# A change to a kernel

A Trainium2 kernel in raw Bass. Each change is traced through the code before it is run; then its result is given, and at the end why.

## The inputs

From the reference program:

~~~python
kernel_name = 'mk_early_fusion_embed_d1_tok_img768_r4_4c2aba'
~~~

The reference program's inputs, by name, type and shape:

~~~text
x: float32 [16, 3, 112, 112]
x_txt: int32 [16, 128]
L0_tok_W: float32 [192, 768]
L0_tok_b: float32 [192]
L0_txt_color_W: float32 [4, 64]
L0_txt_shape_W: float32 [4, 64]
L0_txt_quantity_W: float32 [4, 64]
L0_txt_special_W: float32 [6, 192]
L0_attn_w_qkv: float32 [576, 192]
L0_attn_w_out: float32 [192, 192]
L0_attn_b_out: float32 [192]
L0_ffn_w1: float32 [192, 96]
L0_ffn_b1: float32 [96]
L0_ffn_w2: float32 [96, 8]
L0_ffn_b2: float32 [8]
L0_ffn_down_w: float32 [8, 192, 256]
L0_ffn_down_b: float32 [8, 256]
L0_ffn_up_w: float32 [8, 256, 192]
L0_ffn_gamma: float32 [192]
L0_ffn_beta: float32 [192]
~~~

## The kernel

This version passes the check below. Parts that the changes do not touch are left out, as marked.

~~~python
from contextlib import ExitStack
import numpy as np
import concourse.bass as bass
from concourse import mybir
F32 = mybir.dt.float32
BF16 = mybir.dt.bfloat16
I32 = mybir.dt.int32
ALU = mybir.AluOpType
ACT = mybir.ActivationFunctionType
AX_X = mybir.AxisListType.X
B = 16
NI, NT = 49, 128
N = NI + NT
T = B * N
C = 192
CP = C // 2
H, D = 12, 16
# ... lines 18 to 21 left out
E, ED = 8, 256
LN_EPS = 1e-5
GATE_EPS = 1e-8
BLK = 472
NBLK = T // BLK
TT = 118
SUB = BLK // TT
TPAD = T + 16
QW = 192
REST = N - 128
PW = 64 + REST
UNITS = 3
PAIRS = H // 2
NPAIR = B * PAIRS
PER = 2 * PAIRS
# ... lines 37 to 45 left out
def wait(eng, sem, value):
    if not (isinstance(value, int) and value <= 0):
        eng.wait_ge(sem, value)
# ... lines 49 to 55 left out
def build(nc, a, out):
    with ExitStack() as ctx:
        def sb(name, shape, dt=F32):
            return ctx.enter_context(nc.sbuf_tensor(name, shape, dt))
        def sem(name):
            return ctx.enter_context(nc.semaphore(name))
        bank = [ctx.enter_context(nc.psum_tensor(f"bank{i}", [128, 512], F32)) for i in range(8)]
        parts_dram = nc.dram_tensor("qk_parts", (3, 2 * C, TPAD), BF16).ap()
        hT = sb("hT", [CP, 2, T])
        hn = sb("hn", [CP, 2, TPAD])
        w_tok = sb("w_tok", [128, KP, C])
        b_tok = sb("b_tok", [CP, 2])
# ... lines 68 to 74 stand in the diff
        qk_scale = sb("qk_scale", [128, 3])
        w_v = sb("w_v", [CP, 2, C])
        w_o = sb("w_o", [128, GROUPS, C])
        b_o = sb("b_o", [CP, 2])
        ident = sb("ident", [128, 128])
# ... lines 80 to 87 stand in the diff
        b2 = sb("b2", [TT, E])
        earlier = sb("earlier", [TT, E, E])
        down_b = sb("down_b", [128, 2 * E])
        gamma = sb("gamma", [TT, C])
        beta = sb("beta", [TT, C])
# ... lines 93 to 99 stand in the diff
            v = area[0:shape[0], at:at + words]
            if dt is not F32:
                v = v.bitcast(dt)
            names = ["x", "y", "z"][:len(shape) - 1]
            if len(names) > 1:
                v = v.rearrange(f"p ({' '.join(names)}) -> p {' '.join(names)}",
                                **dict(zip(names[1:], shape[2:])))
            return v, at + words
# ... lines 108 to 111 left out
        for u in range(2):
            q_st[u], o = carve(area_a, o, [128, H, QW], BF16)
            k_st[u], o = carve(area_a, o, [128, H, N], BF16)
        part, o = [None] * 2, 0
        rest = [None] * 2
        for u in range(2):
            part[u], o = carve(area_b, o, [128, 9, BLK], BF16)
# ... lines 119 to 139 stand in the diff
        neg_max = [sb(f"neg_max{u}", [128, UNITS]) for u in range(2)]
        e1 = [sb(f"e1_{u}", [128, UNITS, N]) for u in range(2)]
        sum1 = [sb(f"sum1_{u}", [128, UNITS]) for u in range(2)]
        rsum1 = [sb(f"rsum1_{u}", [128, UNITS]) for u in range(2)]
        att = [sb(f"att{u}", [128, ATW]) for u in range(2)]
# ... lines 145 to 156 stand in the diff
        rank = sb("rank", [TT, NTILE, E])
        shifted = sb("shifted", [TT, NTILE, E])
        expl = sb("expl", [TT, NTILE, E])
        kept = sb("kept", [TT, NTILE, E])
        sum_k = sb("sum_k", [TT, NTILE])
        sum_e = sb("sum_e", [TT, NTILE])
        gate = sb("gate", [TT, NTILE, E])
        gate_b = sb("gate_b", [TT, SUB, E])
        stats = sb("stats", [TT, SUB, 6])
        mv = sb("mv", [TT, SUB, 2])
        rstd_y = sb("rstd_y", [TT, SUB])
        vy = sb("vy", [TT, SUB])
        patch_in, text_in, const_in = sem("patch_in"), sem("text_in"), sem("const_in")
        expert_w_in = sem("expert_w_in")
# ... lines 171 to 178 stand in the diff
        hnb_in = [sem(f"hnb_in{u}") for u in range(2)]
# ... lines 180 to 191 stand in the diff
        IMG_BLKS, IMG_N = 2, NPATCH // 2
        TXT_BLKS, TXT_B = 4, 4
        def batches_before(tokens):
            return -(-tokens // N)
        def blk(t, n, width=BLK):
            return t[:, :, bass.ds(n * BLK, width)]
        CONSTS = 25
        @block.sync
        def _(sp):
            def load(dst, src, s):
                sp.dma_start(dst, src).then_inc(s, 16)
            load(w_tok[:], a["w_tok"], patch_in)
            load(b_tok[:], a["b_tok"], patch_in)
            for k in range(KP):
                load(x_patch[:, k, :], a["x_patch"][:, k, :], patch_in)
            load(tok_i, a["tokens"].partition_broadcast(VOC), text_in)
            for i in range(4):
                load(table[16 * i:16 * i + 16, 0:64], a["color"][i, :].partition_broadcast(16), text_in)
            for i in range(16):
                load(table[4 * i:4 * i + 4, 64:128], a["shape"][i % 4, :].partition_broadcast(4), text_in)
                load(table[4 * i:4 * i + 4, 128:C], a["quantity"], text_in)
# ... lines 213 to 222 stand in the diff
            load(gamma[:], a["gamma"].partition_broadcast(TT), const_in)
            load(beta[:], a["beta"].partition_broadcast(TT), const_in)
            sp.wait_ge(preset, 1)
            for t in range(9):
                load(parts_dram[t // 3, 128 * (t % 3):128 * (t % 3) + 128, T:TPAD], zero[:], pad_stored)
            for n in range(NBLK):
                sp.wait_ge(part_c, 3 * n + 3)
# ... lines 230 to 232 left out
            sp.wait_ge(hn_done, NBLK)
            for u in range(2):
                sp.wait_ge(parts_stored[u], 48 * NBLK // 2)
            sp.wait_ge(pad_stored, 16 * 9)
            sp.wait_ge(embed_txt, 2 * TXT_BLKS)
            sp.wait_ge(embed_img, 2 * IMG_BLKS)
            def loads(it, first, last):
                for u in range(2):
                    tok = it * (2 * N) + u * N
                    wait(sp, v_mm, 2 * it + u - 1)
                    wait(sp, s_mm, PER * it + PAIRS * (u - 1))
                    load(hn_b[u][:], hn[:, :, bass.ds(tok, QW)], hnb_in[u])
                    for s in range(8):
                        rows = slice(16 * s, 16 * s + 16)
                        load(q_st[u][rows], parts_dram[Q_PART[s], 0:C, bass.ds(tok, QW)]
                             .rearrange("(h d) n -> d h n", d=D), stack_in[u])
                        load(k_st[u][rows], parts_dram[K_PART[s], C:2 * C, bass.ds(tok, N)]
                             .rearrange("(h d) n -> d h n", d=D), stack_in[u])
                if first:
# ... lines 252 to 273 stand in the diff
            mm, tp = nc.tensor.matmul, nc.tensor.transpose
            pe.wait_ge(patch_in, 16 * (2 + KP))
            for i in range(IMG_BLKS):
                for m in range(2):
                    for k in range(KP):
                        last = mm(bank[2 * i + m][0:CP, 0:IMG_N], w_tok[:, k, CP * m:CP * m + CP],
                                  x_patch[:, k, IMG_N * i:IMG_N * (i + 1)], start=(k == 0), stop=(k == KP - 1))
                    last.then_inc(embed_mm, 1)
            pe.wait_ge(text_in, 16 * (1 + 4 + 32 + 3))
            pe.wait_ge(onehot_done, 1)
            for i in range(TXT_BLKS):
                for m in range(2):
# ... lines 286 to 288 left out
                    mm(bank[4 + q % 3][0:CP, 0:512], table[:, CP * m:CP * m + CP],
                       onehot[:, 512 * i:512 * i + 512], start=True, stop=True).then_inc(embed_mm, 1)
            def norm(base, n):
                for u in range(2):
                    if base:
                        pe.wait_ge(h_added, batches_before((n + u + 1) * BLK))
# ... lines 295 to 311 stand in the diff
                    pe.wait_ge(hn_done, n + u + 1)
                    for t in range(3):
                        q = 3 * (n + u) + t
                        if q >= 3:
                            pe.wait_ge(rest_a, q - 2)
                        for c in range(2):
                            last = mm(bank[4 + t][:, 0:BLK], w_qk[:, c, 128 * t:128 * t + 128],
                                      hn[:, c, (n + u) * BLK:(n + u + 1) * BLK], start=(c == 0), stop=(c == 1))
                        last.then_inc(qk_mm, 1)
            def attention(it, first, last_it):
                def live(k, unit=1):
                    return (not first or k >= 0) and (not last_it or k < PER // unit)
                def scores(k):
# ... lines 325 to 327 left out
                    wait(pe, exp1_a, PER * it + k - 1)
# ... lines 329 to 333 left out
                    wait(pe, exp1_b, PER * it + k)
                    for e in range(2):
                        last = mm(bank[2][64 * e:64 * e + 64, 0:N], q_st[u][:, h + e, 128:QW],
                                  k_st[u][:, h + e, :], start=True, stop=True)
                    last.then_inc(s_mm, 1)
                def transposes(k):
                    pe.wait_ge(att_done, PER * it + k + 1)
                    wait(pe, exp2_done, PER * it + k)
# ... lines 342 to 348 left out
                    tp(bank[4][:, 0:128], t[:, 128:256], ident[:]).then_inc(tr_mm, 1)
                def values(k):
                    h, u, j = 2 * (k % PAIRS), k // PAIRS % 2, 2 * (k % 2)
                    pe.wait_ge(exp2_done, PER * it + k + 1)
                    if k % 2 == 0:
                        wait(pe, o_out, PER // 2 * it + k // 2)
                    if k % PAIRS == 0:
                        pe.wait_ge(v_out, 2 * it + k // PAIRS + 1)
# ... lines 357 to 359 left out
                    mm(o[:, 0:N], v_hi[u][0:REST, h // 2, :], hi[0:REST, 0:N], start=False, stop=True)
                    o = bank[5][32 * j + 32:32 * j + 64, :]
                    for dst, at in ((slice(0, 128), 128 + PW), (slice(128, N), 192)):
                        w = dst.stop - dst.start
                        mm(o[:, dst], v_lo[u][:, h + 1, :], lo[:, at:at + w], start=True, stop=False)
                        last = mm(o[:, dst], v_hi[u][64:PW, h // 2, :], hi[64:PW, dst],
                                  start=False, stop=True)
# ... lines 367 to 374 stand in the diff
                    wait(pe, h_added, 2 * it + b - 2)
                    halves = w_v[:, :, :].rearrange("p c (i e d) -> p c e i d", e=2, d=D)
                    for c in range(2):
                        mm(bank[7][:, 0:C], hn_b[u][:, c, 0:128], w_v[:, c, :], start=(c == 0), stop=(c == 1))
                    for e in range(2):
                        for c in range(2):
                            last = mm(bank[7][64 * e:64 * e + 64, C:C + CP], hn_b[u][:, c, 128:QW],
                                      halves[:, c, e], start=(c == 0), stop=(c == 1))
                    last.then_inc(v_mm, 1)
                def out_proj(b):
                    pe.wait_ge(onorm_done, PER // 2 * it + GROUPS * b + GROUPS)
                    pe.wait_ge(v_out, 2 * it + (min(b + 3, 2) if last_it else b + 3))
                    wait(pe, h_added, 2 * it + b)
                    for m in range(2):
                        for g in range(GROUPS):
                            last = mm(bank[7][0:CP, N * m:N * m + N], w_o[:, g, CP * m:CP * m + CP],
                                      o_norm[b % 2][:, g, :], start=(g == 0), stop=(g == GROUPS - 1))
                    last.then_inc(proj_mm, 1)
                for s in pair_steps(first, last_it):
                    if first and s == -2:
                        v_proj(0)
                    if live(s + 2):
                        scores(s + 2)
                    if live(s):
                        transposes(s)
                    if live(s - 1):
# ... lines 401 to 406 stand in the diff
                        out_proj((s - 10) // PAIRS)
            looped(pe, attention)
            for n in range(0, NBLK, 2):
                norm(NBLK, n)
                for u in range(2):
                    pe.wait_ge(hn_done, NBLK + n + u + 1)
                    for c in range(2):
                        last = mm(bank[4 + u][0:CP, 0:BLK], w1[:, c, :], hn[:, c, (n + u) * BLK:(n + u + 1) * BLK],
                                  start=(c == 0), stop=(c == 1))
                    last.then_inc(g1_mm, 1)
                for u in range(2):
                    pe.wait_ge(g1_done, n + u + 1)
                    wait(pe, logit_done, n + u)
                    for s in range(SUB):
                        last = mm(bank[6][0:TT, E * s:E * s + E], g1[u][:, TT * s:TT * s + TT], w2[:],
                                  start=True, stop=True)
                    last.then_inc(logit_mm, 1)
            pe.wait_ge(expert_w_in, 32)
            pe.wait_ge(logit_done, NBLK)
            def experts(i, first):
                def down(e):
                    for half in range(2):
                        q = 2 * e + half
                        if not (first and q < 4):
                            pe.wait_ge(z_done, 2 * E * i + q - 3)
                        for c in range(2):
                            last = mm(bank[q % 4][:, 0:BLK], w_down[:, c, ED * e + 128 * half:][:, 0:128],
                                      hn[:, c, bass.ds(i * BLK, BLK)], start=(c == 0), stop=(c == 1))
# ... lines 435 to 443 stand in the diff
                        for half in range(2):
                            last = mm(bank[4 + 2 * (e % 2) + s // 2][0:TT, C * (s % 2):C * (s % 2) + C],
                                      z[e % 2][:, half, TT * s:TT * s + TT], w_up[:, 2 * e + half, :],
# ... lines 447 to 460 stand in the diff
                    up(e)
            experts(0, True)
            with pe.Fori(1, NBLK, 1) as i:
                experts(i, False)
        @block.scalar
        def _(act):
            fn = nc.scalar.activation
            act.wait_ge(patch_in, 16 * (2 + KP))
            for i in range(IMG_BLKS):
                for m in range(2):
                    act.wait_ge(embed_mm, 2 * i + m + 1)
                    dst = hT[:, m, i * 8 * N:(i + 1) * 8 * N].rearrange("p (b n) -> p b n", n=N)[:, :, 0:NI]
# ... lines 473 to 485 stand in the diff
                    if n >= 2:
                        act.wait_ge(parts_stored[u], 24 * n)
                    for t in range(3):
                        q = 3 * (n + u) + t
                        act.wait_ge(qk_mm, q + 1)
                        fn(part[u][:, t, :], bank[4 + t][:, 0:BLK], ACT.Copy,
                           scale=qk_scale[:, t:t + 1]).then_inc(part_a, 1)
                        act.wait_ge(rest_a, q + 1)
                        fn(part[u][:, 3 + t, :], rest[u][:, t, :], ACT.Copy).then_inc(part_b, 1)
            def attention(it, first, last_it):
                def live(k, unit=1):
                    return (not first or k >= 0) and (not last_it or k < PER // unit)
                def exp1(k):
                    act.wait_ge(max_done, PER * it + k + 1)
                    src = [bank[k % 2][:, 0:N], bank[k % 2][:, N:2 * N], bank[2][:, 0:N]]
                    for w in (2, 0, 1):
                        ins = fn(e1[k % 2][:, w, :], src[w], ACT.Exp, bias=neg_max[k % 2][:, w:w + 1],
                                 accum_out=sum1[k % 2][:, w:w + 1])
                        if w == 2:
                            ins.then_inc(exp1_b, 1)
                    ins.then_inc(exp1_a, 1)
                def exp2(k):
                    act.wait_ge(tr_mm, PER * it + k + 1)
                    wait(act, pv_mm, PER * it + k - 1)
                    fn(p_lo[k % 2][:], bank[3][:, 0:T0W], ACT.Exp)
                    fn(p_hi[k % 2][:], bank[4][:, 0:N], ACT.Exp).then_inc(exp2_done, 1)
                def out_raw(g):
# ... lines 513 to 522 stand in the diff
                    fn(v_hi[b % 2][:, :, 0:D], bank[7][:, C:C + CP].rearrange("p (h d) -> p h d", d=D),
                       ACT.Copy).then_inc(v_out, 1)
                for s in pair_steps(first, last_it):
                    if first and s == -1:
# ... lines 527 to 534 stand in the diff
                        exp2(s - 1)
# ... lines 536 to 541 stand in the diff
                    act.wait_ge(g1_mm, n + u + 1)
                    fn(g1[u][:], bank[4 + u][0:CP, 0:BLK], ACT.Gelu, bias=b1[:]).then_inc(g1_done, 1)
            act.wait_ge(route_dve, 1)
            fn(expl[:], shifted[:], ACT.Exp).then_inc(route_exp, 1)
            def experts(i, first):
                for e in range(E):
                    for half in range(2):
                        act.wait_ge(down_mm, 2 * E * i + 2 * e + half + 1)
                        if half == 0 and not (first and e < 2):
# ... lines 551 to 562 stand in the diff
        @block.vector
        def _(dve):
            v = nc.vector
            v.memset(hn[:, :, T:TPAD], 0.0)
            for u in range(2):
# ... lines 568 to 573 stand in the diff
                .then_inc(onehot_done, 1)
            for i in range(TXT_BLKS):
                for m in range(2):
                    q = 2 * i + m
                    dve.wait_ge(embed_mm, 2 * IMG_BLKS + q + 1)
                    dst = hT[:, m, i * TXT_B * N:(i + 1) * TXT_B * N].rearrange("p (b n) -> p b n", n=N)[:, :, NI:N]
                    v.scalar_tensor_tensor(
# ... lines 581 to 599 stand in the diff
                for t in range(3):
                    dve.wait_ge(part_a, 3 * n + t + 1)
                    if n >= 2 and t == 0:
                        dve.wait_ge(part_c, 3 * (n - 1))
                    v.scalar_tensor_tensor(
# ... lines 605 to 611 stand in the diff
                def live(k, unit=1):
                    return (not first or k >= 0) and (not last_it or k < PER // unit)
                def maxima(k):
                    dve.wait_ge(s_mm, PER * it + k + 1)
# ... lines 616 to 619 left out
                def normalise(k):
                    dve.wait_ge(exp1_a, PER * it + k + 1)
                    v.reciprocal(rsum1[k % 2][:], sum1[k % 2][:]).then_inc(rsum_done, 1)
                    wait(dve, tr_mm, PER * it + k - 1)
                    dve.wait_ge(rsum_done, PER * it + k + 1)
                    for w, (at, mask) in enumerate(((0, mask_a), (AT1, mask_r), (AT2, mask_b))):
                        ins = v.scalar_tensor_tensor(
# ... lines 627 to 636 stand in the diff
                        h = hT[:, m, bass.ds(it * (2 * N) + b * N, N)]
                        ins = v.scalar_tensor_tensor(out=h, in0=bank[7][0:CP, N * m:N * m + N],
                                                     scalar=b_o[:, m:m + 1], in1=h, op0=ALU.add, op1=ALU.add)
                    ins.then_inc(h_added, 1)
# ... lines 641 to 646 stand in the diff
                        normalise(s)
                    if (s - 11) % PAIRS == 0 and live((s - 11) // PAIRS, PAIRS):
                        add_out((s - 11) // PAIRS)
            looped(dve, attention)
            def logits(n):
                dve.wait_ge(logit_mm, n + 1)
# ... lines 653 to 663 stand in the diff
            of_e = logit[:].unsqueeze(3).to_broadcast([TT, NTILE, E, E])
            of_j = logit[:].unsqueeze(2).to_broadcast([TT, NTILE, E, E])
            flat = [TT, NTILE, E * E]
# ... lines 667 to 670 left out
            v.tensor_tensor(shifted[:], logit[:], top[:].unsqueeze(2).to_broadcast([TT, NTILE, E]),
                            ALU.subtract).then_inc(route_dve, 1)
# ... lines 673 to 675 left out
            v.tensor_tensor(ge, ge, tri, ALU.mult).then_inc(fin_dve, 1)
# ... lines 677 to 679 left out
            v.tensor_reduce(rank[:], cmp_gt[:], AX_X, ALU.add).then_inc(fin_dve, 1)
            dve.wait_ge(fin_dve, 6)
            dve.wait_ge(route_exp, 1)
            v.scalar_tensor_tensor(out=kept[:].rearrange("p t e -> p (t e)"), in0=rank[:].rearrange("p t e -> p (t e)"),
                                   scalar=1.5, in1=expl[:].rearrange("p t e -> p (t e)"),
                                   op0=ALU.is_lt, op1=ALU.mult).then_inc(fin_dve, 1)
            v.tensor_reduce(sum_e[:], expl[:], AX_X, ALU.add).then_inc(fin_dve, 1)
            dve.wait_ge(fin_dve, 7)
            v.tensor_reduce(sum_k[:], kept[:], AX_X, ALU.add).then_inc(fin_dve, 1)
            dve.wait_ge(fin_dve, 9)
            v.scalar_tensor_tensor(out=sum_k[:], in0=sum_e[:], scalar=GATE_EPS, in1=sum_k[:],
                                   op0=ALU.mult, op1=ALU.add).then_inc(fin_dve, 1)
            dve.wait_ge(fin_dve, 10)
            v.reciprocal(sum_e[:], sum_k[:]).then_inc(fin_dve, 1)
            dve.wait_ge(fin_dve, 11)
            v.tensor_tensor(gate[:], kept[:], sum_e[:].unsqueeze(2).to_broadcast([TT, NTILE, E]),
                            ALU.mult).then_inc(fin_dve, 1)
# ... lines 697 to 716 stand in the diff
                    ins = v.bn_stats(stats[:, s, :], acc[:, s, :])
                ins.then_inc(fin_dve, 1)
                dve.wait_ge(fin_dve, 13 + 3 * i)
                dve.sem_inc(stats_seen, 1)
                for s in range(SUB):
                    ins = v.bn_aggr(mv[:, s, :], stats[:, s, :])
                ins.then_inc(mv_done, 1)
                dve.wait_ge(rstdy_done, i + 1)
                dve.wait_ge(mv_done, i + 1)
                for s in range(SUB):
                    ins = v.tensor_scalar(acc[:, s, :], acc[:, s, :], mv[:, s, 0:1], rstd_y[:, s:s + 1],
                                          ALU.subtract, ALU.mult)
                ins.then_inc(fin_dve, 1)
                dve.wait_ge(fin_dve, 14 + 3 * i)
# ... lines 731 to 739 stand in the diff
        @block.gpsimd
        def _(pool):
# ... lines 742 to 751 stand in the diff
                    for t in range(3):
                        pool.wait_ge(part_b, 3 * (n + u) + t + 1)
                        g.tensor_tensor(part[u][:, 6 + t, :], rest[u][:, t, :], part[u][:, 3 + t, :],
# ... lines 755 to 772 stand in the diff
                g.tensor_tensor(rstd_y[:], vy[:], neg_half[0:TT, :].to_broadcast([TT, SUB]), ALU.pow)\
                    .then_inc(rstdy_done, 1)
            experts(0, True)
            with pool.Fori(1, NBLK, 1) as i:
                experts(i, False)
def constants():
    f = np.float32
    q = np.arange(128)
    k = np.arange(N)
    def mask(rows):
        return np.where((rows % NUM)[:, None] == (k % NUM)[None, :], f(0.5), f(1.0)).astype(f)
    pos = np.arange(NT, dtype=f)[:, None]
    inv = np.exp(-(np.arange(0, C, 2, dtype=f) / f(C)) * f(np.log(10000.0))).astype(f)
    ang = (pos * inv).astype(f)
    pe = np.stack([np.sin(ang), np.cos(ang)], axis=-1).reshape(NT, C).astype(f)
    scale = np.where(np.arange(2 * C) < C, f(D) ** f(-0.5), f(1.0)).astype(f)
    e = np.arange(E)
# ... lines 790 to 797 stand in the diff
        "ident": np.eye(128, dtype=f),
# ... lines 799 to 805 stand in the diff
    import concourse.bacc as bacc
    from concourse.bass_utils import run_bass_kernel_spmd
    i = {k: np.asarray(v) for k, v in inputs.items()}
    def chunks(w):
        return w.reshape(2, CP, -1).transpose(1, 0, 2)
    w_o = np.zeros((4, 32, GROUPS, C), np.float32)
    w_o[:, :D] = i["L0_attn_w_out"].T.reshape(GROUPS, 4, D, C).transpose(1, 2, 0, 3)
# ... lines 813 to 837 left out
~~~

## The check

Each version is built for the chip and then run in the instruction-level simulator with its race detector on. The run must end, and the outputs must be finite and agree with the reference within bounds. A version can fail by a data race, a semaphore race, a deadlock, NaN or inf, wrong values, a read of memory that it has not written, or a refusal by the build. The simulator fills memory that was never written with NaN and refuses most reads of bytes that still belong to an earlier tile. The race detector takes semaphore waits and drains, with what follows from them, as order. Queue order serves between TensorE's matmuls and transposes, except in the row-tile case below; on another engine it does not order a compute instruction's write after an earlier compute instruction's read, whatever the distance. It also counts as data races, when nothing orders them, two engines on one PSUM bank and 32-partition quadrant, reads included; two matmuls from different row tiles of one tiling mode into one bank and quadrant; and two Pool instructions in which different Q7 cores both read or both write the same 16 partitions, the cores being counted from each operand's start partition. A wait on an engine's compute instruction covers its earlier compute instructions. Most reads of SBUF or PSUM bytes last written under another tensor's name are refused, padding included.

## Change 1, to the kernel above

~~~diff
--- before.py
+++ after.py
@@ -68,7 +68,6 @@
         table = sb("table", [VOC, C])
         iota = sb("iota", [VOC, 1])
         pe_sb = sb("pe_sb", [CP, 2, NT])
-        mean_w = sb("mean_w", [CP, CP])
         neg_half = sb("neg_half", [128, 1])
         eps = sb("eps", [TT, 1])
         w_qk = sb("w_qk", [CP, 2, 2 * C])
@@ -80,8 +79,6 @@
         mask_a = sb("mask_a", [128, N])
         mask_r = sb("mask_r", [128, N])
         mask_b = sb("mask_b", [128, N])
-        sel = sb("sel", [128, 128])
-        neg_one = sb("neg_one", [128, 1])
         w1 = sb("w1", [CP, 2, CP])
         b1 = sb("b1", [CP, 1])
         w2 = sb("w2", [CP, E])
@@ -93,7 +90,7 @@
         zero = sb("zero", [128, 16], BF16)
         area_a = sb("area_a", [128, 8960])
         area_b = sb("area_b", [128, 7168])
-        area_c = sb("area_c", [128, 6080])
+        area_c = sb("area_c", [128, 7264])
         def carve(area, at, shape, dt=F32):
             n = int(np.prod(shape[1:]))
             words = n if dt is not BF16 else n // 2
@@ -119,21 +116,18 @@
             rest[u], o = carve(area_b, o, [128, 3, BLK])
         w_down, o = carve(area_b, 0, [CP, 2, E * ED])
         w_up, o = carve(area_b, o, [128, 2 * E, C])
-        xc, sq, var_eps, rstd, o = [None] * 2, [None] * 2, [None] * 2, [None] * 2, 0
-        for u in range(2):
-            xc[u], o = carve(area_c, o, [CP, 2, BLK])
-            sq[u], o = carve(area_c, o, [CP, 2, BLK])
-            var_eps[u], o = carve(area_c, o, [CP, BLK])
-            rstd[u], o = carve(area_c, o, [CP, BLK])
-        z, o = [None] * 2, 0
+        NTILE = NBLK * SUB
+        h2b, o = carve(area_a, 0, [TT, NTILE, C])
+        xn, o = carve(area_c, 0, [TT, NTILE, C])
+        z = [None] * 2
         for u in range(2):
             z[u], o = carve(area_c, o, [128, 2, BLK])
-        xb_n, o = carve(area_c, o, [CP, 2, BLK])
-        xb_h, o = carve(area_c, o, [CP, 2, BLK])
         acc, o = carve(area_c, o, [TT, SUB, C])
-        h2b, o = carve(area_c, o, [TT, SUB, C])
         y_out = sb("y_out", [TT, SUB, C])
-        h2t = sb("h2t", [TT, SUB, C])
+        n_stats = sb("n_stats", [TT, NTILE, 6])
+        n_mv = sb("n_mv", [TT, NTILE, 2])
+        n_var = sb("n_var", [TT, NTILE])
+        n_rstd = sb("n_rstd", [TT, NTILE])
         hn_b = [sb(f"hn_b{u}", [CP, 2, QW]) for u in range(2)]
         v_lo = [sb(f"v_lo{u}", [128, H, 2 * D]) for u in range(2)]
         v_hi = [sb(f"v_hi{u}", [128, PAIRS, 2 * D]) for u in range(2)]
@@ -145,12 +139,11 @@
         p_lo = [sb(f"p_lo{u}", [128, T0W]) for u in range(2)]
         p_hi = [sb(f"p_hi{u}", [128, N]) for u in range(2)]
         o_raw = [sb(f"o_raw{u}", [128, N]) for u in range(2)]
-        sum2 = sb("sum2", [128, N])
-        rsum2 = sb("rsum2", [128, N])
+        rsum2 = sb("rsum2", [128, 2, 4])
+        rsum2_rep = sb("rsum2_rep", [128, 2, 4, 2 * D])
         o_norm = [sb(f"o_norm{u}", [128, GROUPS, N]) for u in range(2)]
         g1 = [sb(f"g1_{u}", [CP, BLK]) for u in range(2)]
         logit = sb("logit", [TT, NBLK * SUB, E])
-        NTILE = NBLK * SUB
         cmp_ge = sb("cmp_ge", [TT, NTILE, E, E])
         cmp_gt = sb("cmp_gt", [TT, NTILE, E, E])
         top = sb("top", [TT, NTILE])
@@ -171,8 +164,9 @@
         preset = sem("preset")
         onehot_done, embed_mm, embed_img, embed_txt = (sem(n) for n in
             ("onehot_done", "embed_mm", "embed_img", "embed_txt"))
-        mean_mm, centred, squared, var_mm, var_out, rstd_done, hn_done = (sem(n) for n in
-            ("mean_mm", "centred", "squared", "var_mm", "var_out", "rstd_done", "hn_done"))
+        h_tp, n_stat, n_mv_done, n_var_done, n_rstd_done, xn_done, xn_tp, hn_done, h2_out, h2b_done = (
+            sem(n) for n in ("h_tp", "n_stat", "n_mv_done", "n_var_done", "n_rstd_done", "xn_done", "xn_tp",
+                             "hn_done", "h2_out", "h2b_done"))
         qk_mm, part_a, rest_a, part_b, part_c, pad_stored = (sem(n) for n in
             ("qk_mm", "part_a", "rest_a", "part_b", "part_c", "pad_stored"))
         parts_stored = [sem(f"parts_stored{u}") for u in range(2)]
@@ -180,12 +174,12 @@
         stack_in = [sem(f"stack_in{u}") for u in range(2)]
         s_mm, max_done, exp1_b, exp1_a, rsum_done, att_done, tr_mm, exp2_done, pv_mm = (sem(n) for n in
             ("s_mm", "max_done", "exp1_b", "exp1_a", "rsum_done", "att_done", "tr_mm", "exp2_done", "pv_mm"))
-        v_mm, v_out, o_out, sum2_mm, sum2_out, rsum2_done, onorm_done, proj_mm, h_added = (sem(n) for n in
-            ("v_mm", "v_out", "o_out", "sum2_mm", "sum2_out", "rsum2_done", "onorm_done", "proj_mm", "h_added"))
+        v_mm, v_out, o_out, sum2_tp, rsum2_done, rep_done, rsum2_tp, onorm_done, proj_mm, h_added = (sem(n) for n in
+            ("v_mm", "v_out", "o_out", "sum2_tp", "rsum2_done", "rep_done", "rsum2_tp", "onorm_done", "proj_mm", "h_added"))
         g1_mm, g1_done, logit_mm, logit_done, route_dve, route_exp = (sem(n) for n in
             ("g1_mm", "g1_done", "logit_mm", "logit_done", "route_dve", "route_exp"))
-        down_mm, z_done, up_mm, acc_done, xb_in, trx_mm, xn_out, h2_out, h2b_done = (sem(n) for n in
-            ("down_mm", "z_done", "up_mm", "acc_done", "xb_in", "trx_mm", "xn_out", "h2_out", "h2b_done"))
+        down_mm, z_done, up_mm, acc_done = (sem(n) for n in
+            ("down_mm", "z_done", "up_mm", "acc_done"))
         gate_cp, fin_dve, stats_seen, mv_done, vy_done, rstdy_done, y_done, y_stored = (sem(n) for n in
             ("gate_cp", "fin_dve", "stats_seen", "mv_done", "vy_done", "rstdy_done", "y_done", "y_stored"))
         block = ctx.enter_context(nc.Block())
@@ -213,10 +207,10 @@
             load(table[64:VOC, :], a["special"], text_in)
             load(iota[:], a["iota"], text_in)
             load(pe_sb[:], a["pe"], text_in)
-            for dst, name in ((mean_w, "mean_w"), (neg_half, "neg_half"), (eps, "eps"), (w_qk, "w_qk"),
+            for dst, name in ((neg_half, "neg_half"), (eps, "eps"), (w_qk, "w_qk"),
                               (qk_scale, "qk_scale"), (w_v, "w_v"), (w_o, "w_o"), (b_o, "b_o"),
                               (ident, "ident"), (mask_a, "mask_a"), (mask_b, "mask_b"), (mask_r, "mask_r"),
-                              (sel, "sel"), (neg_one, "neg_one"), (w1, "w1"),
+                              (w1, "w1"),
                               (b1, "b1"), (w2, "w2"), (earlier, "earlier"), (down_b, "down_b")):
                 load(dst[:], a[name], const_in)
             load(b2[:], a["b2"].partition_broadcast(TT), const_in)
@@ -252,22 +246,12 @@
                     load(w_down, a["w_down"], expert_w_in)
                     load(w_up, a["w_up"], expert_w_in)
             looped(sp, loads)
-            sp.wait_ge(hn_done, 2 * NBLK)
-            sp.wait_ge(logit_mm, NBLK)
-            def load_xb(i):
-                wait(sp, trx_mm, 2 * i)
-                load(xb_n, blk(hn, i), xb_in)
-                load(xb_h, blk(hT, i), xb_in)
             out_v = out.rearrange("(t p) c -> p t c", p=TT)
-            load_xb(0)
-            with sp.Fori(0, NBLK - 1, 1) as i:
-                sp.wait_ge(trx_mm, 2 * i + 2)
-                load(xb_n, blk(hn, i + 1), xb_in)
-                load(xb_h, blk(hT, i + 1), xb_in)
+            sp.wait_ge(y_done, 1)
+            sp.dma_start(out_v[:, 0:SUB, :], y_out[:]).then_inc(y_stored, 16)
+            with sp.Fori(1, NBLK, 1) as i:
                 sp.wait_ge(y_done, i + 1)
                 sp.dma_start(out_v[:, bass.ds(i * SUB, SUB), :], y_out[:]).then_inc(y_stored, 16)
-            sp.wait_ge(y_done, NBLK)
-            sp.dma_start(out_v[:, (NBLK - 1) * SUB:, :], y_out[:]).then_inc(y_stored, 16)
             sp.wait_ge(y_stored, 16 * NBLK)
         @block.tensor
         def _(pe):
@@ -295,17 +279,22 @@
                     else:
                         pe.wait_ge(embed_img, 2 * IMG_BLKS)
                         pe.wait_ge(embed_txt, 2 * TXT_BLKS)
-                    for c in range(2):
-                        last = mm(bank[u][0:CP, 0:BLK], mean_w[:], hT[:, c, (n + u) * BLK:(n + u + 1) * BLK],
-                                  start=(c == 0), stop=(c == 1))
-                    last.then_inc(mean_mm, 1)
-                for u in range(2):
-                    pe.wait_ge(squared, base + n + u + 1)
-                    for c in range(2):
-                        last = mm(bank[2 + u][0:CP, 0:BLK], mean_w[:], sq[u][:, c, :],
-                                  start=(c == 0), stop=(c == 1))
-                    last.then_inc(var_mm, 1)
-            pe.wait_ge(const_in, 16 * 22)
+                    for s in range(SUB):
+                        t = SUB * (n + u) + s
+                        for c in range(2):
+                            last = tp(bank[2 * u + s // 2][0:TT, C * (s % 2) + CP * c:][:, 0:CP],
+                                      hT[:, c, TT * t:TT * t + TT], ident[0:CP, 0:CP])
+                    last.then_inc(h_tp, 1)
+                for u in range(2):
+                    pe.wait_ge(xn_done, base + n + u + 1)
+                    if base:
+                        pe.wait_ge(h2_out, n + u + 1)
+                    for s in range(SUB):
+                        for c in range(2):
+                            last = tp(bank[2 * u + c][0:CP, TT * s:TT * s + TT],
+                                      xn[:, SUB * (n + u) + s, CP * c:CP * c + CP], ident[0:TT, 0:TT])
+                    last.then_inc(xn_tp, 1)
+            pe.wait_ge(const_in, 16 * 19)
             for n in range(0, NBLK, 2):
                 norm(0, n)
                 for u in range(2):
@@ -367,8 +356,14 @@
                     last.then_inc(pv_mm, 1)
                 def sums(g):
                     pe.wait_ge(o_out, PER // 2 * it + g + 1)
-                    wait(pe, sum2_out, PER // 2 * it + g)
-                    mm(bank[6][:, 0:N], sel[:], o_raw[g % 2][:], start=True, stop=True).then_inc(sum2_mm, 1)
+                    wait(pe, onorm_done, PER // 2 * it + g)
+                    tp(bank[6][:, 0:128], o_raw[g % 2][:, 0:128], ident[:])
+                    tp(bank[6][0:REST, 128:256], o_raw[g % 2][:, 128:N], ident[:]).then_inc(sum2_tp, 1)
+                def sums_back(g):
+                    pe.wait_ge(rep_done, PER // 2 * it + g + 1)
+                    rep = rsum2_rep[:].rearrange("p c j d -> p c (j d)")
+                    tp(bank[6][:, 256:384], rep[:, 0, :], ident[:])
+                    tp(bank[6][:, 384:384 + REST], rep[0:REST, 1, :], ident[0:REST, 0:REST]).then_inc(rsum2_tp, 1)
                 def v_proj(b):
                     u = b % 2
                     pe.wait_ge(hnb_in[u], it * 16 + 16 * (b // 2) + 16)
@@ -401,6 +396,8 @@
                         values(s - 1)
                     if s % 2 == 1 and live((s - 3) // 2, 2):
                         sums((s - 3) // 2)
+                    if s % 2 == 0 and live((s - 4) // 2, 2):
+                        sums_back((s - 4) // 2)
                     if (s + 4) % PAIRS == 0 and live((s + 4) // PAIRS, PAIRS) and (s >= 0):
                         v_proj((s + 4) // PAIRS)
                     if (s - 10) % PAIRS == 0 and live((s - 10) // PAIRS, PAIRS):
@@ -435,9 +432,6 @@
                         last.then_inc(down_mm, 1)
                 def up(e):
                     pe.wait_ge(z_done, 2 * E * i + 2 * e + 2)
-                    if e < 2:
-                        pe.wait_ge(xn_out, i + 1)
-                        pe.wait_ge(h2_out, i + 1)
                     if not (first and e < 2):
                         pe.wait_ge(acc_done, E * i + e - 1)
                     for s in range(SUB):
@@ -447,14 +441,6 @@
                                       start=(half == 0), stop=(half == 1))
                     last.then_inc(up_mm, 1)
                 down(0)
-                pe.wait_ge(xb_in, 32 * i + 32)
-                wait(pe, acc_done, E * i)
-                for k, src in enumerate((xb_n, xb_h)):
-                    for s in range(SUB):
-                        for c in range(2):
-                            last = tp(bank[4 + 2 * k + s // 2][0:TT, C * (s % 2) + CP * c:][:, 0:CP],
-                                      src[:, c, TT * s:TT * s + TT], ident[0:CP, 0:CP])
-                    last.then_inc(trx_mm, 1)
                 for e in range(E):
                     if e + 1 < E:
                         down(e + 1)
@@ -473,13 +459,19 @@
                     fn(dst, bank[2 * i + m][0:CP, 0:IMG_N].rearrange("p (b n) -> p b n", n=NI), ACT.Identity,
                        bias=b_tok[:, m:m + 1]).then_inc(embed_img, 1)
             def norm(base, n):
-                for u in range(2):
-                    act.wait_ge(centred, base + n + u + 1)
-                    fn(sq[u], xc[u], ACT.Square).then_inc(squared, 1)
-                for u in range(2):
-                    act.wait_ge(var_mm, base + n + u + 1)
-                    fn(var_eps[u], bank[2 + u][0:CP, 0:BLK], ACT.Copy, bias=LN_EPS).then_inc(var_out, 1)
-            act.wait_ge(const_in, 16 * 22)
+                if base:
+                    for u in range(2):
+                        act.wait_ge(h_tp, base + n + u + 1)
+                        for s in range(0, SUB, 2):
+                            ins = fn(h2b[:, SUB * (n + u) + s:SUB * (n + u) + s + 2, :],
+                                     bank[2 * u + s // 2][0:TT, 0:2 * C], ACT.Copy)
+                        ins.then_inc(h2_out, 1)
+                for u in range(2):
+                    act.wait_ge(xn_tp, base + n + u + 1)
+                    for c in range(2):
+                        ins = fn(hn[:, c, (n + u) * BLK:(n + u + 1) * BLK], bank[2 * u + c][0:CP, 0:BLK], ACT.Copy)
+                    ins.then_inc(hn_done, 1)
+            act.wait_ge(const_in, 16 * 19)
             for n in range(0, NBLK, 2):
                 norm(0, n)
                 for u in range(2):
@@ -513,10 +505,6 @@
                     act.wait_ge(pv_mm, PER * it + 2 * g + 2)
                     wait(act, onorm_done, PER // 2 * it + g - 1)
                     fn(o_raw[g % 2][:], bank[5][:, 0:N], ACT.Copy).then_inc(o_out, 1)
-                def sum_copy(g):
-                    act.wait_ge(sum2_mm, PER // 2 * it + g + 1)
-                    wait(act, rsum2_done, PER // 2 * it + g)
-                    fn(sum2[:], bank[6][:, 0:N], ACT.Copy).then_inc(sum2_out, 1)
                 def v_copy(b):
                     act.wait_ge(v_mm, 2 * it + b + 1)
                     fn(v_lo[b % 2][:, :, 0:D], bank[7][:, 0:C].rearrange("p (h d) -> p h d", d=D), ACT.Copy)
@@ -527,8 +515,6 @@
                         v_copy(0)
                     if s % 2 == 1 and live((s - 3) // 2, 2):
                         out_raw((s - 3) // 2)
-                    if s % 2 == 0 and live((s - 4) // 2, 2):
-                        sum_copy((s - 4) // 2)
                     if live(s + 1):
                         exp1(s + 1)
                     if live(s - 1):
@@ -536,6 +522,8 @@
                     if (s + 3) % PAIRS == 0 and live((s + 3) // PAIRS, PAIRS) and s >= 0:
                         v_copy((s + 3) // PAIRS)
             looped(act, attention)
+            for u in range(2):
+                act.wait_ge(hnb_in[u], 16 * B // 2)
             for n in range(0, NBLK, 2):
                 norm(NBLK, n)
                 for u in range(2):
@@ -551,12 +539,6 @@
                             act.wait_ge(up_mm, E * i + e - 1)
                         fn(z[e % 2][:, half, :], bank[(2 * e + half) % 4][:, 0:BLK], ACT.Gelu,
                            bias=down_b[:, 2 * e + half:2 * e + half + 1]).then_inc(z_done, 1)
-                    if e == 0:
-                        act.wait_ge(trx_mm, 2 * i + 2)
-                        wait(act, h2b_done, i)
-                        for s in range(0, SUB, 2):
-                            ins = fn(h2t[:, s:s + 2, :], bank[6 + s // 2][0:TT, 0:2 * C], ACT.Copy)
-                        ins.then_inc(h2_out, 1)
             experts(0, True)
             with act.Fori(1, NBLK, 1) as i:
                 experts(i, False)
@@ -568,6 +550,7 @@
                 v.memset(v_lo[u][:], 1.0)
                 v.memset(v_hi[u][:], 1.0)
                 v.memset(att[u][:], 0.0)
+            v.memset(bank[6][:], 1.0)
             v.memset(zero[:], 0.0).then_inc(preset, 1)
             dve.wait_ge(text_in, 16 * (1 + 4 + 32 + 3))
             v.tensor_scalar(onehot, tok_i, float(VOC - 1), iota[:, 0:1], ALU.min, ALU.is_equal)\
@@ -581,19 +564,30 @@
                         out=dst, in0=bank[4 + q % 3][0:CP, :].rearrange("p (b n) -> p b n", n=NT),
                         scalar=float(C) ** 0.5, in1=pe_sb[:, m, :].unsqueeze(1).to_broadcast([CP, TXT_B, NT]),
                         op0=ALU.mult, op1=ALU.add).then_inc(embed_txt, 1)
-            def both(t):
-                return t.unsqueeze(1).to_broadcast([CP, 2, BLK])
-            def norm(base, n, after):
-                for u in range(2):
-                    dve.wait_ge(mean_mm, base + n + u + 1)
-                    v.tensor_tensor(xc[u], blk(hT, n + u), both(bank[u][0:CP, 0:BLK]), ALU.subtract)\
-                        .then_inc(centred, 1)
-                for u in range(2):
-                    dve.wait_ge(rstd_done, base + n + u + 1)
-                    dve.wait_ge(centred, base + n + u + 1)
-                    v.tensor_tensor(blk(hn, n + u), xc[u], both(rstd[u]), ALU.mult).then_inc(hn_done, 1)
-                    after(u)
-            dve.wait_ge(const_in, 16 * 22)
+            def norm(base, n):
+                for u in range(2):
+                    k = base + n + u + 1
+                    t0 = SUB * (n + u)
+                    dve.wait_ge(h_tp, k)
+                    for s in range(SUB):
+                        ins = v.bn_stats(n_stats[:, t0 + s, :],
+                                         bank[2 * u + s // 2][0:TT, C * (s % 2):C * (s % 2) + C])
+                    ins.then_inc(n_stat, 1)
+                    dve.wait_ge(n_stat, k)
+                    for s in range(SUB):
+                        ins = v.bn_aggr(n_mv[:, t0 + s, :], n_stats[:, t0 + s, :])
+                    ins.then_inc(n_mv_done, 1)
+                for u in range(2):
+                    k = base + n + u + 1
+                    dve.wait_ge(n_rstd_done, k)
+                    if base:
+                        dve.wait_ge(h2_out, n + u + 1)
+                    for s in range(SUB):
+                        t = SUB * (n + u) + s
+                        ins = v.tensor_scalar(xn[:, t, :], bank[2 * u + s // 2][0:TT, C * (s % 2):C * (s % 2) + C],
+                                              n_mv[:, t, 0:1], n_rstd[:, t:t + 1], ALU.subtract, ALU.mult)
+                    ins.then_inc(xn_done, 1)
+            dve.wait_ge(const_in, 16 * 19)
             dve.wait_ge(embed_img, 2 * IMG_BLKS)
             dve.wait_ge(embed_txt, 2 * TXT_BLKS)
             def split(n):
@@ -605,7 +599,7 @@
                         out=rest[n % 2][:, t, :], in0=bank[4 + t][:, 0:BLK], scalar=qk_scale[:, t:t + 1],
                         in1=part[n % 2][:, t, :], op0=ALU.mult, op1=ALU.subtract).then_inc(rest_a, 1)
             for n in range(0, NBLK, 2):
-                norm(0, n, lambda u: None)
+                norm(0, n)
                 split(n)
                 split(n + 1)
             def attention(it, first, last_it):
@@ -627,10 +621,15 @@
                             out=att[k % 2][:, at:at + N], in0=e1[k % 2][:, w, :],
                             scalar=rsum1[k % 2][:, w:w + 1], in1=mask[:], op0=ALU.mult, op1=ALU.mult)
                     ins.then_inc(att_done, 1)
+                def reciprocals(g):
+                    dve.wait_ge(sum2_tp, PER // 2 * it + g + 1)
+                    wait(dve, rep_done, PER // 2 * it + g)
+                    sums = bank[6][:, 0:256].rearrange("p (c j d) -> p c j d", c=2, j=4)[:, :, :, D]
+                    v.reciprocal(rsum2[:], sums).then_inc(rsum2_done, 1)
                 def scale_out(g):
-                    dve.wait_ge(rsum2_done, PER // 2 * it + g + 1)
+                    dve.wait_ge(rsum2_tp, PER // 2 * it + g + 1)
                     v.tensor_tensor(o_norm[g // GROUPS % 2][:, g % GROUPS, :], o_raw[g % 2][:],
-                                    rsum2[:], ALU.mult).then_inc(onorm_done, 1)
+                                    bank[6][:, 256:256 + N], ALU.mult).then_inc(onorm_done, 1)
                 def add_out(b):
                     dve.wait_ge(proj_mm, 2 * it + b + 1)
                     for m in range(2):
@@ -641,6 +640,8 @@
                 for s in pair_steps(first, last_it):
                     if s % 2 == 1 and live((s - 5) // 2, 2):
                         scale_out((s - 5) // 2)
+                    if s % 2 == 0 and live((s - 4) // 2, 2):
+                        reciprocals((s - 4) // 2)
                     if live(s + 1):
                         maxima(s + 1)
                     if live(s):
@@ -653,11 +654,8 @@
                 v.tensor_tensor(logit[:, SUB * n:SUB * n + SUB, :],
                                 bank[6][0:TT, 0:SUB * E].rearrange("p (s e) -> p s e", e=E),
                                 b2[:].unsqueeze(1).to_broadcast([TT, SUB, E]), ALU.add).then_inc(logit_done, 1)
-            for u in range(2):
-                dve.wait_ge(hnb_in[u], 16 * B // 2)
-            dve.wait_ge(h_added, B)
             for n in range(0, NBLK, 2):
-                norm(NBLK, n, lambda u: None)
+                norm(NBLK, n)
                 logits(n)
                 logits(n + 1)
             dve.wait_ge(logit_done, NBLK)
@@ -697,20 +695,16 @@
             dve.wait_ge(fin_dve, 12)
             def experts(i, first):
                 v.tensor_copy(gate_b[:], gate[:, bass.ds(i * SUB, SUB), :]).then_inc(gate_cp, 1)
-                dve.wait_ge(trx_mm, 2 * i + 1)
                 wait(dve, y_done, i)
-                for s in range(0, SUB, 2):
-                    ins = v.tensor_copy(acc[:, s:s + 2, :].rearrange("p s c -> p (s c)"), bank[4 + s // 2][0:TT, 0:2 * C])
-                ins.then_inc(xn_out, 1)
                 dve.wait_ge(gate_cp, i + 1)
-                dve.wait_ge(xn_out, i + 1)
                 for e in range(E):
                     dve.wait_ge(up_mm, E * i + e + 1)
                     wait(dve, acc_done, E * i + e)
                     for s in range(SUB):
+                        before = acc[:, s, :] if e else xn[:, bass.ds(i * SUB + s, 1), :].squeeze(1)
                         ins = v.scalar_tensor_tensor(
                             out=acc[:, s, :], in0=bank[4 + 2 * (e % 2) + s // 2][0:TT, C * (s % 2):C * (s % 2) + C],
-                            scalar=gate_b[:, s, e:e + 1], in1=acc[:, s, :], op0=ALU.mult, op1=ALU.add)
+                            scalar=gate_b[:, s, e:e + 1], in1=before, op0=ALU.mult, op1=ALU.add)
                     ins.then_inc(acc_done, 1)
                 dve.wait_ge(acc_done, E * i + E)
                 for s in range(SUB):
@@ -731,9 +725,9 @@
                 v.tensor_tensor(acc, acc, gamma[:].unsqueeze(1).to_broadcast([TT, SUB, C]), ALU.mult)\
                     .then_inc(fin_dve, 1)
                 dve.wait_ge(fin_dve, 15 + 3 * i)
-                dve.wait_ge(h2b_done, i + 1)
+                dve.wait_ge(h2b_done, 1)
                 wait(dve, y_stored, 16 * i)
-                v.tensor_tensor(y_out[:], acc, h2b, ALU.add).then_inc(y_done, 1)
+                v.tensor_tensor(y_out[:], acc, h2b[:, bass.ds(i * SUB, SUB), :], ALU.add).then_inc(y_done, 1)
             experts(0, True)
             with dve.Fori(1, NBLK, 1) as i:
                 experts(i, False)
@@ -742,10 +736,15 @@
             g = nc.gpsimd
             def norm(base, n):
                 for u in range(2):
-                    pool.wait_ge(var_out, base + n + u + 1)
-                    g.tensor_tensor(rstd[u], var_eps[u], neg_half[0:CP, :].to_broadcast([CP, BLK]), ALU.pow)\
-                        .then_inc(rstd_done, 1)
-            pool.wait_ge(const_in, 16 * 22)
+                    k = base + n + u + 1
+                    t = slice(SUB * (n + u), SUB * (n + u + 1))
+                    pool.wait_ge(n_mv_done, k)
+                    g.tensor_tensor(n_var[:, t], n_mv[:, t, 1], eps[:].to_broadcast([TT, SUB]), ALU.add)\
+                        .then_inc(n_var_done, 1)
+                    pool.wait_ge(n_var_done, k)
+                    g.tensor_tensor(n_rstd[:, t], n_var[:, t], neg_half[0:TT, :].to_broadcast([TT, SUB]), ALU.pow)\
+                        .then_inc(n_rstd_done, 1)
+            pool.wait_ge(const_in, 16 * 19)
             for n in range(0, NBLK, 2):
                 norm(0, n)
                 for u in range(2):
@@ -755,18 +754,17 @@
                                         ALU.subtract).then_inc(part_c, 1)
             def attention(it, first, last_it):
                 for j in range(PER // 2):
-                    pool.wait_ge(sum2_out, PER // 2 * it + j + 1)
-                    wait(pool, onorm_done, PER // 2 * it + j)
-                    g.tensor_tensor(rsum2[:], sum2[:], neg_one[:].to_broadcast([128, N]), ALU.pow)\
-                        .then_inc(rsum2_done, 1)
+                    pool.wait_ge(rsum2_done, PER // 2 * it + j + 1)
+                    wait(pool, rsum2_tp, PER // 2 * it + j)
+                    g.tensor_copy(rsum2_rep[:], rsum2[:].unsqueeze(3).to_broadcast([128, 2, 4, 2 * D]))\
+                        .then_inc(rep_done, 1)
             looped(pool, attention)
             for n in range(0, NBLK, 2):
                 norm(NBLK, n)
+            pool.wait_ge(h2_out, NBLK)
+            g.tensor_tensor(h2b, h2b, beta[:].unsqueeze(1).to_broadcast([TT, NTILE, C]), ALU.add)\
+                .then_inc(h2b_done, 1)
             def experts(i, first):
-                pool.wait_ge(h2_out, i + 1)
-                wait(pool, y_done, i)
-                g.tensor_tensor(h2b, h2t[:], beta[:].unsqueeze(1).to_broadcast([TT, SUB, C]), ALU.add)\
-                    .then_inc(h2b_done, 1)
                 pool.wait_ge(mv_done, i + 1)
                 g.tensor_tensor(vy[:], mv[:, :, 1], eps[:].to_broadcast([TT, SUB]), ALU.add).then_inc(vy_done, 1)
                 pool.wait_ge(vy_done, i + 1)
@@ -790,8 +788,6 @@
     return {
         "iota": np.arange(VOC, dtype=f)[:, None],
         "pe": pe.T.reshape(2, CP, NT).transpose(1, 0, 2),
-        "mean_w": np.full((CP, CP), 1.0 / C, f),
-        "neg_one": np.full((128, 1), -1.0, f),
         "eps": np.full((TT, 1), LN_EPS, f),
         "neg_half": np.full((128, 1), -0.5, f),
         "qk_scale": scale.reshape(3, 128).T,
@@ -799,7 +795,6 @@
         "mask_a": mask(q),
         "mask_b": mask(128 + q % 64),
         "mask_r": np.roll(mask(q), REST, axis=1),
-        "sel": (q[:, None] == q[None, :] // 32 * 32 + D).astype(f),
         "earlier": np.broadcast_to((e[None, :] < e[:, None]).astype(f), (TT, E, E)),
     }
 def kernel(**inputs):
~~~

### Trace

1. Diff, in order.
- Removes `mean_w`, `sel`, `neg_one`, `sum2`, `h2t`.
- `area_c` goes 6080 to 7264 words. `xn` and `h2b` become whole-sequence buffers, `h2b` in `area_a` and `xn` in `area_c`.
- Adds `n_stats`, `n_mv`, `n_var`, `n_rstd`, `rsum2_rep`; `rsum2` shrinks to [128,2,4].
- Renames semaphores.
- SP: 19 constants, no `xb` loads, simpler output loop.
- PE `norm`: transposes of hT into banks 0-3, then transposes of `xn` back.
- PE attention: `sums` and new `sums_back` on bank 6. Experts lose the transposes and the `xn_out`/`h2_out` waits.
- ACT `norm`: copies `h2b` (second pass) and `hn`. `sum_copy` goes. A wait on `hnb_in` is added.
- DVE: memset of bank 6, bn_stats norm, `reciprocals`, and `scale_out` reading PSUM. The first expert reads `xn`.
- Pool: add and pow on [118,4], `rsum2_rep` copy, one `h2b` add.

2. Sizes. T = 16*177 = 2832, NBLK = 6, SUB = 4, NTILE = 24. `xn` is 24*192 = 4608 words; two `z` of 944 give 6496; `acc` of 768 ends at 7264, exactly the area. `h2b` needs 4608 of 8960. Growth is 4736 + 32 + 1024 + 960 = 6752 B; removed are 384 + 512 + 4 + 3072 + 1416 = 5388 B. The net is +1364 B per partition.

3. Constants. The loop list has 16 names (`neg_half`, `eps`, `w_qk`, `qk_scale`, `w_v`, `w_o`, `b_o`, `ident`, three masks, `w1`, `b1`, `w2`, `earlier`, `down_b`), and b2, gamma and beta make 19. All four engines wait on `16 * 19`, which agrees.

4. Bank 6 startup. Does `v.memset(bank[6][:], 1.0)` collide with the text matmuls that use bank 4+q%3? PE waits on `onehot_done`, which a later DVE instruction raises, so the memset is covered.

5. Attention sums, shapes. `tp(bank[6][:, 0:128], o_raw[..][:, 0:128])` gives tokens by 128 rows, and the second gives 49 by 128. `reciprocals` picks column 32j+16, where the ones in `v_lo`/`v_hi` left the sum. Rows 49-127 of the second half hold the memset or later matmul data, so they are written, and `rep[0:REST, 1, :]` never uses their result. The back-transposes fill columns 256-383 and 384-432, so `bank[6][:, 256:256 + N]` is fully covered. `scale_out` has one PSUM input (bank 6) and one SBUF input, which is legal.

6. Attention sums, order. For g=0: `sum2_tp`=1, DVE reciprocal, `rsum2_done`=1, Pool copy, `rep_done`=1, `sums_back`, `rsum2_tp`=1, `scale_out`, `onorm_done`=1. `sums(1)` waits `onorm_done` >= 1. PE and DVE therefore alternate on bank 6. `o_raw[g%2]` is rewritten only after `onorm_done` >= g-1, which follows both readers of g-2. `rsum2` is guarded by `rep_done` >= g and `rsum2_rep` by `rsum2_tp` >= j.

7. Can this chain deadlock? At s=3 PE does `sums(0)`, and ACT's `out_raw(0)` needs pv_mm 2 from PE s=2. At s=4 DVE does `reciprocals(0)` before `maxima(5)` and `normalise(4)`; its producer is PE s=3. PE s=4 runs `transposes(4)` and `values(3)`, then `sums_back(0)`. DVE s=5 takes `scale_out(0)`, before PE s=5 reaches `sums(1)`. Every wait points to an earlier or same-step action, without a cycle. A middle step (s=8: `reciprocals(2)`, `sums_back(2)`; s=9: `scale_out(2)`) has the same shape.

8. First norm pass, n=0. For each u, PE writes eight transposes to banks 2u and 2u+1, and `h_tp` reaches 1, 2. DVE runs bn_stats, then bn_aggr after `n_stat`; Pool raises `n_rstd_done`; DVE writes `xn`. PE transposes back after `xn_done`; ACT copies to `hn` after `xn_tp`. ACT does not touch banks 0-3 before that. For n=2 the overwrite of the banks comes after PE waited `hn_done` 2. Pool's add and pow are separated by `n_var_done`, and `hn` is [96, 472] per chunk. This pass is ordered.

9. Second norm pass, n=0, base=6. PE raises `h_tp` to 7 after writing banks 0 and 1. ACT does:
`act.wait_ge(h_tp, base + n + u + 1)` and then `fn(h2b[...], bank[2 * u + s // 2][0:TT, 0:2 * C], ACT.Copy)`, reading bank 0 then bank 1, partitions 0-117.
DVE does: `dve.wait_ge(h_tp, k)` with k=7 and then `v.bn_stats(n_stats[:, t0 + s, :], bank[2 * u + s // 2][0:TT, ...])`, reading banks 0, 0, 1, 1 on the same partitions.
Does anything order the two? DVE's `if base: dve.wait_ge(h2_out, n + u + 1)` stands in the second u loop, ahead of `tensor_scalar` only, after all bn_stats. ACT's branch waits on neither `n_stat` nor `n_mv_done` before its copies. `act.wait_ge(hnb_in[u], ...)` concerns DMA loads. Both engines are released by the same increment, so the reads are unordered.

10. Does a pair of reads matter? The Trainium skill's page on PSUM states that ScalarE and VectorE on one bank and quadrant at once raise PSUM_COLLISION, reads against reads included, and that colliding readers mostly get wrong data. The check counts it as a data race as well. The same pair recurs for u=1 on banks 2 and 3, and at n=2 and n=4 (`h_tp` up to 12).

11. Remaining places. ACT's rewrite of `hn` follows `hnb_in` = 16*8 = 128 on both slots. DVE's removed waits on `hnb_in` and `h_added` are replaced by ACT's wait and by PE's `h_added` wait behind `h_tp`. ACT's `h2b` overwrites q_st/k_st bytes only after PE has finished attention reads that precede `h_tp` 7. Pool's whole `h2b` add follows `h2_out` 6, and DVE's `h2b_done` >= 1 covers all blocks. Expert 0 reads `xn`, completed before `logit_done`. SP stores block 0 at `y_done` 1 and the last at 6. No fault arises here.

12. Weighing. The first pass and attention appear ordered, and the shapes fit. The first fault met is the ACT copy against the DVE bn_stats on banks 0-3 in the second norm pass, present on every schedule because no wait separates them. The forecast is a data race by PSUM bank conflict.

Verdict before the run: it fails with a data race (chance of passing: 5 in 100).

### Result

The version failed with a data race.

~~~text
PsumBankConflict: PSUM bank conflict (core 0): Activation READ(bank0) and the earlier DVE READ(bank0) both use PSUM bank 0, partitions 0-31, and nothing orders them: the earlier instruction is DVE instruction #814 and engine Activation is only synchronized with DVE instructions through #810.
Prior Instruction I-3591 : DVE BNStats out=[dt.float32@n_stats_set+6:[[144, 118], [1, 6]]] in=[dt.float32@bank0_set+192:[[512, 118], [1, 192]]] 
Current Instruction I-2699 : ACT Activation wait:S[h_tp]>=7 out=[dt.float32@area_a_set:[[8960, 118], [1, 384]]] in=[dt.float32@bank0_set:[[512, 118], [1, 384]], 0, 1, 0] func=ActivationFunctionType.Copy 
~~~

## Trying a fix

Step 9 found this fault. ACT I-2699, released by `h_tp` at 7, copies bank 0 to `h2b`; DVE #814 (I-3591) is the `bn_stats` of bank 0 at column 192, and ACT is synchronized only through #810. The `h2_out` wait must stand before the statistics, for both `u`.

~~~diff
--- before.py
+++ after.py
@@ -570,4 +570,6 @@
                     t0 = SUB * (n + u)
                     dve.wait_ge(h_tp, k)
+                    if base:
+                        dve.wait_ge(h2_out, n + u + 1)
                     for s in range(SUB):
                         ins = v.bn_stats(n_stats[:, t0 + s, :],
@@ -581,6 +583,4 @@
                     k = base + n + u + 1
                     dve.wait_ge(n_rstd_done, k)
-                    if base:
-                        dve.wait_ge(h2_out, n + u + 1)
                     for s in range(SUB):
                         t = SUB * (n + u) + s
~~~

In the second pass `bn_stats` starts only after ACT's copies of the same two banks, and the later `tensor_scalar` follows through DVE's own wait. `h2_out` needs only `h_tp`, so no cycle arises, and its counts 1 to 6 match the six blocks. PE still waits on it before overwriting. No space is added. The expert phase has not been reached by the run, so a fault hidden there is the main risk; its waits look complete. Chance of passing: 83 in 100.

The patched version passed the check.

The pass confirms that DVE's statistics now follow ACT's copies, on the modelled timing and without a deadlock; the patched version was not run on a chip. The patch cures the fault and gives up DVE starting first. "must stand before the statistics" is too strong: ACT waiting on `n_stat` would also order the pair. "`h2_out` needs only `h_tp`" is false: ACT also passes `hnb_in` first, and from n = 2 `g1_mm`.

## Why change 1 failed

The rule comes from the stated check: two engines on one PSUM bank and quadrant, reads included, need an order, and one increment that releases both gives none. Before the change the two engines read different banks: in `norm` DVE read banks 0-1 and ACT banks 2-3, and in the experts' transposes DVE read banks 4-5 and ACT banks 6-7.

A chip could be harmed: the Trainium skill's PSUM page reports PSUM_COLLISION and mostly wrong data for a ScalarE read with a VectorE read when they overlap. This version on a chip: not run.

The trace in hindsight. The forecast was right. Step 9 decided it: it saw that DVE's `h2_out` wait stands ahead of `tensor_scalar` only, after all `bn_stats`. The recount gives base + n + u + 1 = 7 for the first conflict and 12 for the last block, 6752 B added against 5388 B removed, and 16 + 3 = 19 constants. The result settles the doubt over two reads: they are reported. Step 2 formed no space total; the build got as far as the simulator. Steps 6 and 7, on the attention chain, fit the report's first conflict lying after attention, and the patched version's pass bears them out.

To carry over. When a change lets a second engine read or write a PSUM bank, for instance after the same matmul or transpose increment, check that waits, directly or through other engines, order the two engines' accesses to each bank and quadrant, and see which of the accesses each wait really precedes.
